# A change to a kernel

A Trainium2 kernel in Tile. Each change is traced through the code before it is run; then its result is given, and at the end why.

## The inputs

From the reference program:

~~~python
kernel_name = 'mk_adj_resnorm_d4_adj_128_860c49'
~~~

The reference program's inputs, by name, type and shape:

~~~text
x: float32 [2708, 128]
adj: float32 [2708, 2708]
L1_gnn_msg_w: float32 [128, 256]
L1_gnn_msg_b: float32 [128]
L1_gnn_upd_w: float32 [128, 256]
L1_gnn_upd_b: float32 [128]
L1_gnn_ln_w: float32 [128]
L1_gnn_ln_b: float32 [128]
L2_gnn_W: float32 [128, 128]
L2_gnn_b: float32 [128]
L2_gnn_gamma: float32 [128]
L2_gnn_beta: float32 [128]
L3_gnn_w1: float32 [4, 128, 128]
L3_gnn_w2: float32 [4, 128, 128]
L3_gnn_a: float32 [4, 128]
L3_gnn_Wlin: float32 [4, 128, 128]
L3_gnn_w: float32 [512, 128]
~~~

## The kernel

This version passes the check below. Parts that the changes do not touch are left out, as marked.

~~~python
from contextlib import ExitStack
import concourse.bass as bass
import concourse.tile as tile
from concourse import mybir
from concourse.bass import ds
from concourse.masks import make_identity
from concourse._compat import with_exitstack
FP = mybir.dt.float32
AF = mybir.ActivationFunctionType
ALU = mybir.AluOpType
AX = mybir.AxisListType
PSUM = bass.MemoryType.PSUM
P = 128
N = 2708
D = 128
NFULL = N // P
NREM = N - NFULL * P
NBLK = NFULL + 1
# ... lines 19 to 33 left out
GROUPS = [(0, SPLIT), (SPLIT, NBLK)]
# ... lines 35 to 49 left out
TAKEN = [0, 1, 2, NFULL, *range(3, 19), 20, 19]
# ... lines 51 to 80 left out
):
    nc = tc.nc
    const = ctx.enter_context(tc.tile_pool(name="const", bufs=1))
    ident = const.tile([P, P], FP, name="ident")
    make_identity(nc, ident)
    x_nat = const.tile([P, NBLK, D + 1], FP, name="x_nat")
    nc.gpsimd.memset(x_nat[:, NFULL, :], 0.0)
    nc.gpsimd.memset(x_nat[:, :, D : D + 1], 1.0)
    for b0, b1 in ((0, 3), (3, NFULL)):
        nc.scalar.dma_start(
            x_nat[:, b0:b1, 0:D], x[b0 * P : b1 * P, :].rearrange("(b p) d -> p b d", p=P)
        )
    nc.scalar.dma_start(x_nat[0:NREM, NFULL, 0:D], x[NFULL * P : N, :])
    xs = x_nat[:, :, 0:D]
    def column(pool, src, name):
        t = pool.tile([P, 1], FP, name=name)
        nc.scalar.dma_start(t, src.unsqueeze(1))
# ... lines 98 to 102 left out
    def over_blocks(row):
        return row.unsqueeze(1).to_broadcast((P, NBLK, D))
    def layernorm(pool, h, dst):
        red = pool.tile([P, NBLK], FP, name="ln_red")
        rstd = pool.tile([P, NBLK], FP, name="ln_rstd")
        sq = pool.tile([P, NBLK, D], FP, name="ln_sq")
        nc.vector.tensor_reduce(red, h, AX.X, ALU.add)
        nc.vector.tensor_scalar(red, red, 1.0 / D, None, ALU.mult)
        nc.vector.tensor_tensor(
            h, h, red.unsqueeze(2).to_broadcast((P, NBLK, D)), ALU.subtract
        )
        nc.scalar.activation(sq, h, AF.Square)
        nc.vector.tensor_reduce(rstd, sq, AX.X, ALU.add)
# ... lines 116 to 118 left out
        nc.vector.tensor_tensor(
            dst, h, rstd.unsqueeze(2).to_broadcast((P, NBLK, D)), ALU.mult
        )
    turn = [0]
    def evacuate(dst, src):
# ... lines 124 to 126 left out
        else:
            nc.scalar.copy(dst, src)
    def transposed_x(pool, psum):
        xt = pool.tile([P, N], FP, name="xt")
        for c0, cw in CHUNKS:
            pt = psum.tile([P, 512], FP, name="pt_x", tag="pt")
            for o in range(0, cw, P):
                n = min(P, cw - o)
                nc.tensor.transpose(
                    pt[:, o : o + n], x_nat[0:n, (c0 + o) // P, 0:D], ident[0:n, 0:n]
                )
            evacuate(xt[:, c0 : c0 + cw], pt[:, 0:cw])
        return xt
    def transposed_weight(pool, psum, src, name):
        raw = pool.tile([P, P], FP, name="raw_w", tag="raw_w", bufs=2)
        nc.scalar.dma_start(raw, src)
        pt = psum.tile([P, 512], FP, name="pt_w", tag="pt")
        nc.tensor.transpose(pt[:, 0:P], raw, ident)
        t = pool.tile([P, P], FP, name=name)
        nc.vector.tensor_copy(t, pt[:, 0:P])
        return t
    def transpose_rows(psum, dst, rows, n):
        for c0, cw in CHUNKS:
            pt = psum.tile([P, 512], FP, name="pt_r", tag="pt")
            pv = pt.rearrange("p (b i) -> p b i", i=P)
            full = cw // P
            for o in range(0, cw, P):
                k = min(P, cw - o)
                nc.tensor.transpose(
                    pv[0:k, o // P, 0:n], rows[0:n, c0 + o : c0 + o + k], ident[0:n, 0:n]
                )
            b0 = c0 // P
            if full:
                evacuate(dst[:, b0 : b0 + full, 0:n], pv[:, 0:full, 0:n])
            if cw % P:
                evacuate(dst[0 : cw % P, b0 + full, 0:n], pv[0 : cw % P, full, 0:n])
    keep = ctx.enter_context(tc.tile_pool(name="keep", bufs=1))
    tables = ctx.enter_context(tc.tile_pool(name="tables", bufs=1, space=bass.MemoryType.DRAM))
# ... lines 165 to 171 stand in the diff
    RW = HD + D + HEADS
    t2_dram = tables.tile([NBLK * P, RW], FP, name="t2_dram")
    ls = keep.tile([P, NBLK, LW], FP, name="ls")
    idx = keep.tile([P, NBLK, SLOTS], I32, name="idx")
    perm = keep.tile([P, NBLK], I32, name="perm")
    flag = keep.tile([P, 1], I32, name="flag")
    wrong = keep.tile([P, NBLK, 5], FP, name="wrong")
    nc.gpsimd.memset(wrong, 0.0)
    lists3 = keep.tile([P, 6, LW], FP, name="lists3")
    nc.gpsimd.memset(lists3, 0.0)
    idx3 = keep.tile([P, CHUNK3[NB3]], I32, name="idx3")
    val3 = keep.tile([P, CHUNK3[NB3]], FP, name="val3")
    rank = keep.tile([P, NBLK], I32, name="rank")
    node3 = keep.tile([P, NB3, 2], FP, name="node3")
    nc.gpsimd.memset(node3, 0.0)
    to3 = keep.tile([P, NB3], I32, name="to3")
    in32 = keep.tile([P, 1], FP, name="in32")
    wrong3 = keep.tile([P, NB3], FP, name="wrong3")
    nc.gpsimd.memset(wrong3, 0.0)
    ones = keep.tile([P, P], FP, name="ones")
    nc.gpsimd.memset(ones, 1.0)
    def natural(dram, b0, b1):
        return dram[b0 * P : b1 * P, :].rearrange("(b p) w -> p b w", p=P)
    def gather(dst, table, index):
# ... lines 196 to 237 left out
    def deviation(small, n, count, h, sums, newton=True):
        var = small.tile([P, 4], FP, name="ln_var")
        junk = small.tile([P, D], BF, name="ln_junk")
        nc.vector.tensor_scalar(sums, sums, -1.0 / D, None, ALU.mult)
        for j in range(count):
            nc.scalar.activation(
                junk[0:n], h[:, j, :], AF.Square, bias=sums[:, j : j + 1],
# ... lines 245 to 255 left out
    def normalised(small, n, count, h, sums, dst, newton=True):
        var = deviation(small, n, count, h, sums, newton)
        for j in range(count):
            nc.vector.tensor_scalar(
                dst[:, j, :], h[:, j, :], sums[:, j : j + 1], var[0:n, j : j + 1],
                ALU.add, ALU.mult,
            )
    def quads():
        parts = [(b, 4) for b in range(0, 20, 4)] + [(20, 1), (21, 1)]
        return [(b, c, BLOCKS[b + c - 1][1]) for b, c in parts]
    graph = ExitStack()
    own_ps = graph.enter_context(tc.tile_pool(name="own_ps", bufs=1, space=PSUM))
    def banks(name):
        return [bank.tile([P, 512], FP, name=f"{name}{i}", tag="bank") for i in range(6)]
    with ExitStack() as layer:
        ring = layer.enter_context(tc.tile_pool(name="ring", bufs=RING))
        work = layer.enter_context(tc.tile_pool(name="work", bufs=1))
        small = layer.enter_context(tc.tile_pool(name="small", bufs=2))
# ... lines 274 to 276 left out
        sums_ps = part.enter_context(tc.tile_pool(name="sums_ps", bufs=7, space=PSUM))
# ... lines 278 to 284 left out
        for t in (k1, k2):
            nc.gpsimd.memset(t[:, NFULL, :], 0.0)
# ... lines 287 to 301 left out
        def weight(src, name):
            raw = small.tile([P, P], FP, name="raw_w")
            nc.sync.dma_start(raw, src)
            pt = own_ps.tile([P, 512], FP, name="pt_w", tag="own")
            nc.tensor.transpose(pt[:, 0:P], raw, ident)
            t = work.tile([P, P], FP, name=name)
            nc.scalar.copy(t, pt[:, 0:P])
            return t
        accs0 = [sums_ps.tile([P, 512], FP, name=f"acc0_{i}", tag="bank") for i in range(7)]
        def acc_parts(jb):
            if jb == NFULL:
# ... lines 313 to 325 left out
        def count_and_sum(b, rows):
            r0, n = BLOCKS[b]
            for jb in sorted(range(NBLK), key=lambda jb: (jb != b, b == 0 or jb != NFULL, jb)):
# ... lines 329 to 396 left out
        def ranking(g):
            b0, b1 = GROUPS[g]
            nb, rows = b1 - b0, min(N, b1 * P) - b0 * P
            key = small.tile([P, nb], FP, name=f"key{g}", bufs=1)
            nkey = small.tile([P, nb], FP, name=f"nkey{g}", bufs=1)
            nc.vector.tensor_scalar(
                nkey, node[:, b0:b1], -1.0, float(b0 * P + rows - 1), ALU.mult, ALU.add
            )
            nc.vector.scalar_tensor_tensor(
                key, cnt[:, b0:b1], 2048.0, nkey, ALU.mult, ALU.add
            )
            nc.vector.tensor_scalar(nkey, key, -1.0, None, ALU.mult)
            pk = own_ps.tile([P, 512], FP, name="pk", tag="own")
            nc.tensor.transpose(pk[0:nb, 0:P], key, ident)
            key_t = small.tile([nb, P], FP, name=f"key_t{g}", bufs=1)
            nc.scalar.copy(key_t, pk[0:nb, 0:P])
            nc.scalar.dma_start(key_dram[b0:b1, :], key_t)
            key_row = work.tile([P, SPLIT, P], FP, name="key_row")
            nc.scalar.dma_start(key_row[:, 0:nb, :], key_dram[b0:b1, :].partition_broadcast(P))
# ... lines 416 to 423 left out
        def ranked(g):
            b0, b1 = GROUPS[g]
            rows = min(N, b1 * P) - b0 * P
            nc.vector.tensor_scalar(
                rank[:, b0:b1], above[g], 0.5, 0.5 * (rows - 1) + b0 * P, ALU.mult, ALU.add
            )
        def lists(b0, b1):
            nb = b1 - b0
# ... lines 432 to 436 left out
            v1 = k1[:, b0:b1, 0 : SLOTS - 1]
            for at, of in ((0, diag), (SLOTS, node), (2 * SLOTS, cnt), (2 * SLOTS + 1, node)):
                nc.scalar.copy(rows[:, :, at], of[:, b0:b1])
            nc.vector.tensor_copy(code, k2[:, b0:b1, 0 : SLOTS - 1])
# ... lines 441 to 455 left out
        def place(b0, b1, rows):
            for b in range(b0, b1):
# ... lines 458 to 460 left out
                for before in placing if b < SPLIT else []:
                    tc.declare_no_dep(
                        did, before, query=mybir.DependencyQuery.ANY_SYNC,
                        reason="each row has a place of its own",
                    )
                placing.append(did)
        def sorted_lists(g):
            b0, b1 = GROUPS[g]
            full = min(b1, NFULL)
            parts = [(b0, full, P)] + ([(NFULL, NBLK, NREM)] if b1 > full else [])
# ... lines 471 to 498 left out
        def spread(b, po, c0):
# ... lines 500 to 502 left out
            for i, k0 in enumerate((0, SLOTS)):
                part = mine.tile([P, g, c], FP, name=f"spread{g}", tag="spread", bufs=2)
                nc.vector.tensor_tensor(
                    part,
                    lists3[:, b % 6, k0 : k0 + c].unsqueeze(1).to_broadcast((P, g, c)),
                    of_row[g].unsqueeze(2).to_broadcast((P, g, c)),
# ... lines 509 to 538 left out
        for g in KINDS:
# ... lines 540 to 544 left out
            of_row[g] = keep.tile([P, g], FP, name=f"of_row{g}")
# ... lines 546 to 548 left out
            of_chunk[g] = keep.tile([P, j, 4], FP, name=f"of_chunk{g}")
            nc.vector.tensor_tensor(
                of_chunk[g], w.unsqueeze(2).to_broadcast((P, j, 4)),
                four.unsqueeze(1).to_broadcast((P, j, 4)), ALU.mult,
# ... lines 553 to 561 left out
        for i in range(RING):
            take(taken.pop(0))
            if i == 1:
                line = adj[0:1, 0:1]
                for b0, count, n in ((0, NFULL, P), (NFULL, 1, NREM)):
# ... lines 567 to 580 left out
        lnb = row_on_all(work, ln_b, "lnb")
        w2_l2 = work.tile([P, D], FP, name="w2_l2")
        nc.scalar.dma_start(w2_l2, l2_w)
        for b in range(SPLIT):
            run(extract(b, rows_of[b]))
            if b == SPLIT - 1:
                run(place(7, SPLIT, lists(7, SPLIT)))
            for _ in range(2 if b == 2 else 1):
                if taken:
                    take(taken.pop(0))
            if b == 7:
                ranking(0)
            if b == SPLIT - 2:
                nc.vector.tensor_scalar(wrong[:, :, 4], diag, 0.0, None, ALU.is_lt)
                ranked(0)
                run(place(0, 7, lists(0, 7)))
        deg = work.tile([P, 24], FP, name="deg")
        zero = work.tile([P, 24], FP, name="deg_zero")
        nc.vector.memset(deg, 1.0)
        for k in range(7):
            nc.vector.tensor_copy(
                deg[:, 3 * k : 3 * k + 3],
                accs0[k][:, 0 : 3 * (D + 1)].rearrange("p (j e) -> p j e", e=D + 1)[:, :, D],
            )
# ... lines 605 to 610 stand in the diff
        nc.vector.tensor_scalar(zero, zero, -1.0, 1.0, ALU.mult, ALU.add)
        nc.vector.tensor_tensor(deg, deg, zero, ALU.mult)
        brief = part.enter_context(tc.tile_pool(name="brief", bufs=3))
        def layer0(b0, count, n):
            h = brief.tile([P, 4, D], FP, name="h0", bufs=5)
            sums = brief.tile([P, 4], FP, name="sums0", bufs=5)
            var = brief.tile([P, 4], FP, name="var0", bufs=5)
            for j in range(count):
                jb = b0 + j
                k, c0, f0, f1 = acc_parts(jb)[0]
                f1 = min(f1, D)
                two = f1 < D
                nc.vector.scalar_tensor_tensor(
                    h[0:n, j, 0:f1], accs0[k][0:n, c0 : c0 + f1], deg[0:n, jb : jb + 1],
                    xs[0:n, jb, 0:f1], ALU.mult, ALU.add,
                    **({} if two else {"accum_out": sums[0:n, j : j + 1]}),
                )
                if two:
                    nc.vector.scalar_tensor_tensor(
                        h[0:n, j, f1:D], tails[0:n, 0:3], deg[0:n, jb : jb + 1],
                        xs[0:n, jb, f1:D], ALU.mult, ALU.add,
                    )
                    nc.vector.tensor_reduce(sums[0:n, j : j + 1], h[0:n, j, :], AX.X, ALU.add)
            sums, v = sums[0:n, 0:count], var[0:n, 0:count]
            nc.vector.tensor_scalar(sums, sums, -1.0 / D, None, ALU.mult)
            for j in range(count):
                junk = small.tile([P, D], BF, name="ln_junk")
                nc.scalar.activation(
                    junk[0:n], h[0:n, j, :], AF.Square, bias=sums[:, j : j + 1],
                    accum_out=v[:, j : j + 1],
                )
            yield
            nc.vector.tensor_scalar(v, v, 1.0 / D, EPS, ALU.mult, ALU.add)
# ... lines 644 to 653 stand in the diff
            yield
# ... lines 655 to 661 stand in the diff
            pm = sums_ps.tile([P, 4, D], FP, name="pm_d", tag="bank")
            for j in range(count):
                nc.tensor.matmul(
# ... lines 665 to 681 stand in the diff
                        did, before, query=mybir.DependencyQuery.ANY_SYNC,
                        reason="each row has a place of its own",
                    )
                known.append(did)
        known = [0]
        running = []
        ranking(1)
        for quad in [(NFULL, 1, NREM), *quads()[:-1]]:
            running.append(layer0(*quad))
            for steps in reversed(list(running)):
                if next(steps, "done") == "done":
                    running.remove(steps)
        ranked(1)
        known[0] = 1
        while running:
            for steps in reversed(list(running)):
                if next(steps, "done") == "done":
                    running.remove(steps)
        sorted_lists(0)
        part.close()
        hand.close()
        msgs = layer.enter_context(tc.tile_pool(name="msgs", bufs=5))
        mine = layer.enter_context(tc.tile_pool(name="mine", bufs=2))
        bank = graph.enter_context(tc.tile_pool(name="bank", bufs=6, space=PSUM))
        tail_ps = graph.enter_context(tc.tile_pool(name="tail_ps", bufs=1, space=PSUM))
        xw = xs
        def own_row(b):
            n = BLOCKS[b][1]
# ... lines 710 to 716 stand in the diff
            n, kk = BLOCKS[b][1], CAPS[b]
            po = own_ps.tile([P, 512], FP, name="own", tag="own")
            x_st, s_ps = mine.tile([P, P], FP, name="x_st"), po[:, P : 2 * P]
            acc = (po[:, 0:P], po[:, 3 * P : 4 * P])
            nc.tensor.transpose(po[:, 0:n], x_s[0:n, 1, :], ident[0:n, 0:n])
            nc.scalar.copy(x_st[:, 0:n], po[:, 0:n])
            nc.tensor.matmul(s_ps[0:n], lhsT=x_st[:, 0:n], rhs=ws_t, start=True, stop=False)
            nc.tensor.matmul(
                s_ps[0:n], lhsT=ones[0:1, 0:n], rhs=msgb[0:1, :], start=False, stop=True
            )
            parts = mine.tile([P, 2, D], FP, name="parts")
            def weigh(k, m):
                last = acc[k % 2][0:n]
                to = parts[0:n, k % 2, :] if k >= kk - 1 else last
                v = ls[0:n, b, k : k + 1]
                if k < 2:
                    nc.vector.tensor_scalar(to, m, v, None, ALU.mult)
                else:
                    nc.vector.scalar_tensor_tensor(to, m, v, last, ALU.mult, ALU.add)
            mk = x_s[0:n, 0, :]
            nc.vector.tensor_tensor(mk, mk, s_ps[0:n], ALU.add)
            nc.scalar.activation(mk, mk, AF.Gelu)
            weigh(0, mk)
            for c0, c1 in chunks_of(kk):
# ... lines 741 to 745 left out
                nc.vector.tensor_tensor(
                    mk, mk, s_ps[0:n].unsqueeze(1).to_broadcast((n, kc, D)), ALU.add
# ... lines 748 to 754 left out
        def update(b, x_s, x_st, parts):
            n = BLOCKS[b][1]
            tp = tail_ps.tile([P, 512], FP, name="tail")
            for i in range(2):
                nc.tensor.matmul(
                    tp[:, 0:n], lhsT=parts[0:n, i, :], rhs=ident[0:n, 0:n],
# ... lines 761 to 765 left out
            nc.scalar.copy(agg_t[:, 0:n], tp[:, 0:n])
            pn = tp[0:n, P : 2 * P]
            nc.tensor.matmul(pn, lhsT=x_st[:, 0:n], rhs=u1_t, start=True, stop=False)
            nc.tensor.matmul(pn, lhsT=ones[0:1, 0:n], rhs=updb[0:1, :], start=False, stop=False)
# ... lines 770 to 772 left out
            sums = mine.tile([P, 2], FP, name="sums1")
            h, s0, s1 = new[0:n, 0, :], sums[0:n, 0:1], sums[0:n, 1:2]
# ... lines 775 to 785 left out
            nc.tensor.transpose(tp[:, 256 : 256 + n], x_n[0:n, 0, :], ident[0:n, 0:n])
            x_nt = mine.tile([P, P], FP, name="x_nt")
            nc.scalar.copy(x_nt[:, 0:n], tp[:, 256 : 256 + n])
            px = tp[0:n, 384:512]
            nc.tensor.matmul(px, lhsT=x_nt[:, 0:n], rhs=w2_l2, start=True, stop=True)
            nc.scalar.copy(xw[0:n, b, :], px)
        def transposed(b, rows, cleared=False):
            r0, n = BLOCKS[b]
            junk = work.tile([P, N], I8, name="junk")
            nc.scalar.activation(
                junk[0:n, :], rows[0:n, :], AF.Relu, scale=-1.0,
                accum_out=wrong[0:n, b, 0:1],
            )
            if cleared:
                back = small.tile([P, P], FP, name="back")
                nc.scalar.activation(back, ident, AF.Copy, scale=diag[:, b : b + 1])
            for j0 in range(0, NBLK, 4):
                count = min(4, NBLK - j0)
                pt = bank.tile([P, 4, P], FP, name="pt_a", tag="bank")
                at = small.tile([P, 4, P], FP, name="at_sb", bufs=3)
                full = min(count, NFULL - j0)
                for j in range(count):
                    c0, m = BLOCKS[j0 + j]
                    if cleared and j0 + j == b:
                        for i, part in enumerate((rows[0:n, c0 : c0 + m], back[0:n, 0:m])):
                            nc.tensor.matmul(
                                pt[0:m, j, 0:n], lhsT=part, rhs=ident[0:n, 0:n],
                                start=(i == 0), stop=(i == 1),
                            )
                    else:
                        nc.tensor.transpose(
                            pt[0:m, j, 0:n], rows[0:n, c0 : c0 + m], ident[0:n, 0:n]
                        )
                for a, e, m in ((0, full, P), (full, count, NREM)):
                    if e > a:
                        nc.scalar.copy(at[0:m, a:e, 0:n], pt[0:m, a:e, 0:n])
                        q0 = (j0 + a) * P
                        nc.sync.dma_start(
                            at_dram[q0 : q0 + (e - a - 1) * P + m, r0 : r0 + n].rearrange(
                                "(b p) i -> p b i", p=m
                            ),
                            at[0:m, a:e, 0:n],
                        )
        accs2 = []
# ... lines 830 to 841 stand in the diff
                    rhs=xw[0:n, b, :],
                    start=(k == 0 and ib % 4 == 0),
                    stop=(k == NBLK - 1 and ib in (3, 7, 11, 15, 19, 20)),
                )
        def searched_again(b):
            rows, (r0, n) = load(b), BLOCKS[b]
            clear_diagonal(rows[0:n, r0 : r0 + n], n)
            return rows
        rows_of[NFULL] = searched_again(NFULL)
        again = list(range(SPLIT))
        ahead = own_row(0)
        left = list(range(SPLIT, NBLK))
        for i, b in enumerate(TURNS):
            if i == SPLIT - 2:
                sorted_lists(1)
            x_s, ahead = ahead, own_row(TURNS[i + 1]) if i + 1 < NBLK else None
            three = beside3(i)
            if i == 2 or i == SPLIT + 1:
                for b3 in beside3(i + 1):
                    load3(b3)
            for b3 in beside3(i + 2) if three or beside3(i + 1) else []:
                load3(b3)
            x_st, agg = messages(b, x_s, three)
            for _ in range(2 if i < 1 else 1):
# ... lines 866 to 878 left out
            if i == 11:
                accs2.extend(banks("acc2_"))
# ... lines 881 to 884 left out
        nc.vector.tensor_tensor(wrong[:, :, 1], wrong[:, :, 1], cnt, ALU.subtract)
        nc.vector.tensor_scalar(wrong[0:NREM, :, 2], high[0:NREM, :], HIGH, None, ALU.is_ge)
        nc.vector.tensor_scalar(
            wrong[:, 0:NFULL, 2], high[:, 0:NFULL], HIGH, None, ALU.is_ge
# ... lines 889 to 893 left out
            accum_out=odd_sum,
        )
        odd3 = work.tile([P, 1], FP, name="odd3")
        nc.vector.tensor_reduce(odd3, wrong3, AX.X, ALU.add)
        nc.vector.tensor_tensor(odd_sum, odd_sum, odd3, ALU.add)
        pw = tail_ps.tile([P, 512], FP, name="pw", tag="tail")
        nc.tensor.matmul(pw[:, 0:1], lhsT=ones, rhs=odd_sum, start=True, stop=True)
        nc.vector.tensor_copy(flag, pw[:, 0:1])
    layer3 = ExitStack()
    ready = layer3.enter_context(tc.tile_pool(name="ready", bufs=1))
    with ExitStack() as layer:
        work = layer.enter_context(tc.tile_pool(name="bn", bufs=1))
        small = layer.enter_context(tc.tile_pool(name="bn_small", bufs=2))
        hb = work.tile([P, NBLK, D], FP, name="hb")
        x2 = work.tile([P, NBLK, D], FP, name="x2")
        nc.sync.dma_start(x2[:, 0:NFULL, :], natural(x2_dram, 0, NFULL))
        nc.sync.dma_start(x2[0:NREM, NFULL, :], x2_dram[NFULL * P : N, :])
        a_all = keep.tile([P, HEADS, D], FP, name="a_all")
        nc.scalar.dma_start(a_all, att.partition_broadcast(P))
        w1_sb = keep.tile([P, HEADS, D], FP, name="w1_s")
        nc.scalar.dma_start(w1_sb, w1.rearrange("h k o -> k h o"))
        w2_sb = work.tile([P, HEADS, D], FP, name="w2_s")
        nc.scalar.dma_start(w2_sb, w2.rearrange("h k o -> k h o"))
        w_a1 = keep.tile([P, HEADS], FP, name="w_a1")
# ... lines 918 to 951 stand in the diff
        nc.vector.reciprocal(scale, scale)
        nc.vector.tensor_tensor(scale, scale, gamma_row, ALU.mult)
        jrow = ready.tile([P, 8], I32, name="jrow")
        nc.gpsimd.iota(jrow, pattern=[[1, 8]], base=0, channel_multiplier=0)
        copies, same, alike, mask = {}, {}, {}, {}
        def masks(g):
            c, js = P // g, 32 // g
            e = g * c
            row_of = small.tile([P, e], I32, name=f"row_of{g}", tag="row_of", bufs=2)
            nc.gpsimd.iota(row_of, pattern=[[1, g], [0, c]], base=0, channel_multiplier=0)
            start = small.tile([P, g], I32, name=f"start{g}", tag="start", bufs=2)
            nc.gpsimd.iota(start, pattern=[[-c, g]], base=0, channel_multiplier=1)
            first = small.tile([P, 8], FP, name="first", bufs=2)
            nc.vector.tensor_scalar(first, jrow, float(-g), in32, ALU.mult, ALU.add)
            copies[g] = ready.tile([P, js, e], FP, name=f"copies{g}")
            for j in range(js):
                nc.vector.tensor_scalar(
                    copies[g][:, j, :], row_of, first[:, j : j + 1], None, ALU.is_equal
                )
            alike[g] = ready.tile([P, e], FP, name=f"alike{g}")
            nc.vector.tensor_reduce(
                alike[g], copies[g].rearrange("p j e -> p e j"), AX.X, ALU.add
            )
            after = small.tile([P, g], FP, name=f"after{g}", tag="after", bufs=2)
            count = small.tile([P, 1], FP, name="count", bufs=2)
# ... lines 977 to 987 left out
        for b0, count, n in quads():
            h = hb[0:n, b0 : b0 + count]
            nc.vector.tensor_tensor(h, h, broad(scale, n, count), ALU.mult)
            nc.vector.tensor_tensor(h, h, broad(beta_row, n, count), ALU.add)
            nc.vector.scalar_tensor_tensor(h, h, 0.2, h, ALU.mult, ALU.max)
            sums = small.tile([P, 4], FP, name="sums2")
            for j in range(count):
                nc.vector.scalar_tensor_tensor(
                    hb[0:n, b0 + j, :], hb[0:n, b0 + j, :], 1.0, x2[0:n, b0 + j, :],
                    ALU.mult, ALU.add, accum_out=sums[0:n, j : j + 1],
                )
            normalised(
                small, n, count, h, sums[0:n, 0:count], xs[0:n, b0 : b0 + count, :],
# ... lines 1001 to 1007 left out
            for b in range(b0, b0 + count):
                did = scatter(x3_dram, rank[0:n, b : b + 1], xs[0:n, b, :])
                for before in sent:
                    tc.declare_no_dep(
                        did, before, query=mybir.DependencyQuery.ANY_SYNC,
                        reason="each row has a place of its own",
                    )
                sent.append(did)
            pt = bank.tile([P, 512], FP, name="pt_x3", tag="bank")
            for j in range(count):
                nc.tensor.transpose(
                    pt[:, j * P : j * P + n], xs[0:n, b0 + j, :], ident[0:n, 0:n]
                )
            xt = small.tile([P, 512], FP, name="xt3")
            nc.scalar.copy(xt[:, 0:w], pt[:, 0:w])
            for j in range(count):
                at = slice(j * P, j * P + n)
                pm = bank.tile([P, 512], FP, name="pm_t", tag="bank")
                nc.tensor.matmul(pm[0:n], lhsT=xt[:, at], rhs=w2_sb, start=True, stop=True)
# ... lines 1027 to 1031 left out
                nc.scalar.copy(row[0:n], pm[0:n])
# ... lines 1033 to 1040 left out
    with ExitStack() as layer:
        work = layer.enter_context(tc.tile_pool(name="s3", bufs=1))
        mine = layer.enter_context(tc.tile_pool(name="s3_mine", bufs=2))
        got = layer.enter_context(tc.tile_pool(name="s3_got", bufs=GOT))
        small = layer.enter_context(tc.tile_pool(name="s3_small", bufs=3))
# ... lines 1046 to 1048 left out
        ps_t = layer.enter_context(tc.tile_pool(name="s3_ps_t", bufs=1, space=PSUM))
        ps_m = layer.enter_context(tc.tile_pool(name="s3_ps_m", bufs=1, space=PSUM))
# ... lines 1051 to 1056 left out
        for hd in range(HEADS):
            raw = small.tile([P, P], FP, name="raw_wl")
            nc.scalar.dma_start(raw, wlin[hd])
            pt = ps_t.tile([P, 512], FP, name="pt_wl", tag="pt")
            nc.tensor.transpose(pt[:, 0:P], raw, ident)
            t = work.tile([P, P], FP, name=f"wlin_s{hd}")
            nc.vector.tensor_copy(t, pt[:, 0:P])
# ... lines 1064 to 1074 left out
        def chosen(w):
            if w == 32:
                return ident
            if w not in picks:
                picks[w] = work.tile([P, 4 * w], FP, name=f"pick{w}")
                nc.scalar.copy(
                    picks[w].rearrange("p (r w) -> p r w", r=4),
                    ident.rearrange("p (r w) -> p r w", r=4)[:, :, 0:w],
# ... lines 1083 to 1093 left out
        own, closing, finishing, preparing, wide, sums_of = {}, [], [], [], [], {}
        few = ps_m.tile([P, 512], FP, name="few_ps")
# ... lines 1096 to 1099 left out
        def wide_bank(name):
            while wide:
                yield
            wide.append(ps_t.tile([P, 512], FP, name=name, tag="pt"))
        def own_terms(b):
            g, jj = BLOCKS3[b]
            e, q = g * (P // g), 4 * jj
            x_o = own[b][0]
            nc.tensor.transpose(turn_ps, x_o, ident)
            yield
            x_ot = mine.tile([P, P], FP, name="x_ot")
            nc.scalar.copy(x_ot, turn_ps)
# ... lines 1112 to 1118 left out
            nc.scalar.copy(x1, p1)
            wide.clear()
            al = mine.tile([P, 32, HEADS], FP, name="al")
            nc.vector.tensor_tensor(
                al[:, 0:q, :],
                own_ps3.unsqueeze(1).to_broadcast((P, q, HEADS)),
                of_chunk[g].rearrange("p j r -> p (j r)")[:, 0:q].unsqueeze(2).to_broadcast(
# ... lines 1126 to 1136 left out
            nc.scalar.copy(
                al_e[0:e, 0:q, :].rearrange("p q h -> p (q h)"), term_ps[0:e, 0 : q * HEADS]
            )
            own[b] = (x_o, x1, al_e)
        def repeated(b, j, g4):
# ... lines 1142 to 1145 left out
            for r in range(4):
                rows = slice(32 * r, 32 * r + 32)
                nc.tensor.matmul(
                    z3[0:e, r, :] if r < 3 else z1[0:e],
                    lhsT=copies[g][rows, j, :], rhs=own[b][1][rows, :],
                    start=True, stop=r < 3, skip_group_check=r == 3,
                )
            nc.tensor.matmul(
                z1[0:e], lhsT=ident[0:e, 0:e], rhs=g4[0:e, 3, 0:HD],
# ... lines 1155 to 1164 left out
        def products(e, g4, count):
            z = g4[0:e, 0:count, 0:HD]
            nc.vector.scalar_tensor_tensor(
                z, z, 0.0, a_ps[0:e].unsqueeze(1).to_broadcast((e, count, HD)), ALU.max, ALU.mult
# ... lines 1169 to 1177 left out
        def rest(b, js, g4s, sc):
            g, jj = BLOCKS3[b]
            x_o, _, al = own[b]
# ... lines 1181 to 1187 left out
            nc.scalar.activation(s, s, AF.Tanh, scale=0.125)
            nc.scalar.activation(s, s, AF.Exp, scale=8.0)
            yield
            c0 = CHUNK3[b] + 4 * js[0]
            nc.vector.tensor_tensor(
                s, s, val3[0:e, c0 : c0 + k].unsqueeze(2).to_broadcast((e, k, HEADS)), ALU.mult
# ... lines 1194 to 1204 left out
            nc.vector.tensor_tensor(
                wm[0:e, 0:k],
                mask[g][0:e].unsqueeze(1).unsqueeze(3).to_broadcast((e, k, g, HEADS)),
                s.unsqueeze(2).to_broadcast((e, k, g, HEADS)),
# ... lines 1209 to 1224 left out
        def finish(b, po, x_o):
# ... lines 1226 to 1228 left out
            nc.scalar.copy(
# ... lines 1230 to 1241 left out
            nc.scalar.activation(lin[:, :, 0:n], pl[:, :, 0:n], AF.Copy, scale=0.01)
# ... lines 1243 to 1264 left out
            for b0, b1 in TOGETHER3:
                if b1 - 1 == b:
                    yield from normalised3(b0, b1)
        def normalised3(b0, b1):
            sums, v = sums3[:, b0:b1], var3[:, b0:b1]
            nc.vector.tensor_scalar(sums, sums, -1.0 / D, None, ALU.mult)
            yield
            for b in range(b0, b1):
                n = 4 * BLOCKS3[b][0] * BLOCKS3[b][1]
                junk = small.tile([P, D], FP, name="ln_junk")
                nc.scalar.activation(
                    junk[0:n], y[0:n, b, :], AF.Square, bias=sums3[0:n, b : b + 1],
# ... lines 1277 to 1280 left out
            for _ in rsqrt(small, P, b1 - b0, v):
                pass
            yield
            for b in range(b0, b1):
# ... lines 1285 to 1296 left out
        def prepare(b):
            own[b] = (own_rows(b),)
# ... lines 1299 to 1301 left out
        quads = [(b, j) for b, (_, jj) in enumerate(BLOCKS3) for j in range(jj)]
        gathered = {}
        def fetch(i):
            b, j = quads[i]
# ... lines 1306 to 1312 left out
        ahead = repeated(*quads[0], gathered[0])
        for i, (b, j) in enumerate(quads):
# ... lines 1315 to 1324 left out
            if i + 1 < len(quads):
# ... lines 1326 to 1330 left out
            if i + 1 < len(quads):
                while quads[i + 1][0] not in own or len(own[quads[i + 1][0]]) < 3:
                    step()
                ahead = repeated(*quads[i + 1], gathered[i + 1])
# ... lines 1335 to 1346 left out
    def dense_layers():
        nc.scalar.dma_start(
            x_nat[:, 0:NFULL, 0:D], x[0 : NFULL * P, :].rearrange("(b p) d -> p b d", p=P)
        )
        nc.scalar.dma_start(x_nat[0:NREM, NFULL, 0:D], x[NFULL * P : N, :])
        with ExitStack() as layer:
# ... lines 1353 to 1355 left out
            psum = layer.enter_context(tc.tile_pool(name="l0_ps", bufs=4, space=PSUM))
            h = work.tile([P, NBLK, D], FP, name="h0")
            nc.gpsimd.memset(h[:, NFULL, :], 0.0)
            for e0 in range(0, N, 2 * P):
                ew = min(2 * P, N - e0)
                panel = panels.tile([P, NBLK, 2 * P], FP, name="panel")
                nc.sync.dma_start(
                    panel[:, 0:NFULL, 0:ew],
                    adj[0 : NFULL * P, e0 : e0 + ew].rearrange("(b p) e -> p b e", p=P),
                )
                nc.sync.dma_start(panel[0:NREM, NFULL, 0:ew], adj[NFULL * P : N, e0 : e0 + ew])
                for o in range(0, ew, P):
# ... lines 1368 to 1378 left out
                    deg = small.tile([P, 4], FP, name="deg")
                    nc.vector.tensor_copy(deg[0:m, 0:1], acc[0:m, D : D + 1])
                    nc.vector.tensor_scalar(
                        deg[0:m, 1:2], deg[0:m, 0:1], 0.0, None, ALU.is_equal
                    )
                    nc.vector.tensor_scalar(
                        deg[0:m, 2:3], deg[0:m, 1:2], -1.0, 1.0, ALU.mult, ALU.add
                    )
                    nc.vector.tensor_tensor(
                        deg[0:m, 3:4], deg[0:m, 0:1], deg[0:m, 1:2], ALU.add
                    )
                    nc.vector.reciprocal(deg[0:m, 3:4], deg[0:m, 3:4])
                    nc.vector.tensor_tensor(
                        deg[0:m, 3:4], deg[0:m, 3:4], deg[0:m, 2:3], ALU.mult
                    )
                    nc.vector.scalar_tensor_tensor(
                        h[0:m, eb, :],
                        acc[0:m, 0:D],
                        deg[0:m, 3:4],
# ... lines 1398 to 1402 left out
        with ExitStack() as layer:
            work = layer.enter_context(tc.tile_pool(name="l1", bufs=1))
            dram = layer.enter_context(
                tc.tile_pool(name="l1_dram", bufs=1, space=bass.MemoryType.DRAM)
# ... lines 1407 to 1410 left out
            with ExitStack() as part:
                prep = part.enter_context(tc.tile_pool(name="l1_prep", bufs=1))
                psum = part.enter_context(tc.tile_pool(name="l1_ps0", bufs=4, space=PSUM))
# ... lines 1414 to 1424 left out
                nc.gpsimd.memset(d_nat[:, NFULL, :], 0.0)
                for b, (r0, n) in enumerate(BLOCKS):
                    pm = psum.tile([P, 2, D], FP, name="pm", tag="pm")
                    nc.tensor.matmul(
                        pm[0:n, 0, :], lhsT=xt[:, r0 : r0 + n], rhs=ws_t, start=True, stop=True
                    )
                    nc.tensor.matmul(
                        pm[0:n, 1, :], lhsT=xt[:, r0 : r0 + n], rhs=wd_t, start=True, stop=True
                    )
                    nc.vector.tensor_tensor(s_nat[0:n, b, :], pm[0:n, 0, :], msgb[0:n, :], ALU.add)
                    nc.vector.tensor_copy(d_nat[0:n, b, :], pm[0:n, 1, :])
                nc.sync.dma_start(
                    s_dram[0 : NFULL * P, :].rearrange("(b p) d -> p b d", p=P),
                    s_nat[:, 0:NFULL, :],
                )
                nc.sync.dma_start(s_dram[NFULL * P : N, :], s_nat[0:NREM, NFULL, :])
            with ExitStack() as part:
                loads = part.enter_context(tc.tile_pool(name="l1_loads", bufs=2))
                pair = part.enter_context(tc.tile_pool(name="l1_pair", bufs=5))
                psum = part.enter_context(tc.tile_pool(name="l1_ps1", bufs=2, space=PSUM))
# ... lines 1445 to 1452 left out
                def message_block(rows, cols, n):
                    quads = 4 if n == P else 1
                    per = n // quads
# ... lines 1456 to 1458 left out
                    nc.gpsimd.memset(adj_t[:, NFULL, :], 0.0)
                    transpose_rows(psum, adj_t, adj_rows, n)
                    acc = psum.tile([P, D], FP, name="acc1")
                    s_rows = s_dram[rows, :].rearrange("(q r) d -> q r d", q=quads)
                    nz = 0
                    for r0 in range(0, per, RC):
                        s_all = loads.tile([P, 4, RC, D], FP, name="s_all")
                        nc.sync.dma_start(
                            s_all[:, 0:quads],
                            s_rows[:, r0 : r0 + RC, :].partition_broadcast(P),
                        )
                        for r in range(r0, r0 + RC):
                            ms, ws = [], []
                            for q in range(quads):
# ... lines 1473 to 1488 left out
                            for b in range(NBLK):
                                for q in range(quads):
# ... lines 1491 to 1498 left out
                with tc.For_i(0, NFULL, UNROLL) as ib:
                    for u in range(UNROLL):
                        span = ds((ib + u) * P, P)
                        message_block(span, span, P)
                message_block(
                    slice(NFULL * P, N), slice(NFULL * D, NFULL * D + D), NREM
                )
            with ExitStack() as part:
                tail = part.enter_context(tc.tile_pool(name="l1_tail", bufs=1))
                psum = part.enter_context(tc.tile_pool(name="l1_ps2", bufs=3, space=PSUM))
                new = tail.tile([P, NBLK, D], FP, name="new")
                nc.gpsimd.memset(new[:, NFULL, :], 0.0)
                for b, (r0, n) in enumerate(BLOCKS):
                    pt = psum.tile([P, 512], FP, name="pt_a", tag="pt")
                    nc.tensor.transpose(pt[:, 0:n], agg[0:n, b, :], ident[0:n, 0:n])
                    agg_t = tail.tile([P, P], FP, name="agg_t", bufs=3)
                    nc.scalar.copy(agg_t[:, 0:n], pt[:, 0:n])
# ... lines 1516 to 1530 left out
        with ExitStack() as layer:
# ... lines 1532 to 1538 left out
            psum = layer.enter_context(tc.tile_pool(name="l2_ps", bufs=3, space=PSUM))
            with ExitStack() as part:
# ... lines 1541 to 1543 left out
                xw = work.tile([P, NBLK, D], FP, name="xw")
                for b, (r0, n) in enumerate(BLOCKS):
                    pm = psum.tile([P, 512], FP, name="pm2", tag="acc2", bufs=2)
                    nc.tensor.matmul(
                        pm[0:n, 0:D], lhsT=xt[:, r0 : r0 + n], rhs=w_sb, start=True, stop=True
                    )
                    evacuate(xw[0:n, b, :], pm[0:n, 0:D])
                for c0, cw in CHUNKS:
# ... lines 1552 to 1558 left out
                    for b, (j0, k) in enumerate(BLOCKS):
                        pt = psum.tile([P, 512], FP, name="pt2", tag="pt")
                        for o, n, t in rows:
                            nc.tensor.transpose(
                                pt[0:k, o : o + n], t[0:n, j0 : j0 + k], ident[0:n, 0:n]
                            )
                        a_t = cols_pool.tile([P, 512], FP, name="a_t")
                        evacuate(a_t[0:k, 0:cw], pt[0:k, 0:cw])
                        nc.tensor.matmul(
                            acc[:, 0:cw],
                            lhsT=xw[0:k, b, :],
# ... lines 1570 to 1576 left out
            with ExitStack() as part:
                tail = part.enter_context(tc.tile_pool(name="l2_tail", bufs=1))
                mean = tail.tile([P, 1], FP, name="bn_mean")
                var = tail.tile([P, 1], FP, name="bn_var")
                sq = tail.tile([P, N], FP, name="bn_sq")
                nc.vector.tensor_reduce(mean, h_t, AX.X, ALU.add)
                nc.vector.tensor_scalar(mean, mean, 1.0 / N, None, ALU.mult)
                nc.vector.tensor_scalar(h_t, h_t, mean, None, ALU.subtract)
                nc.scalar.activation(sq, h_t, AF.Square)
                nc.vector.tensor_reduce(var, sq, AX.X, ALU.add)
# ... lines 1587 to 1593 left out
                nc.gpsimd.memset(h[:, NFULL, :], 0.0)
                for b, (r0, n) in enumerate(BLOCKS):
                    pt = psum.tile([P, 512], FP, name="pt_h", tag="pt")
                    nc.tensor.transpose(pt[0:n, 0:D], h_t[:, r0 : r0 + n], ident)
                    nc.vector.tensor_tensor(h[0:n, b, :], pt[0:n, 0:D], xs[0:n, b, :], ALU.add)
                layernorm(tail, h, xs)
        with ExitStack() as layer:
            work = layer.enter_context(tc.tile_pool(name="l3", bufs=1))
            y = work.tile([P, NBLK, D], FP, name="y")
            nc.gpsimd.memset(y[:, NFULL, :], 0.0)
# ... lines 1604 to 1612 left out
            with ExitStack() as part:
                prep = part.enter_context(tc.tile_pool(name="l3_prep", bufs=1))
                psum = part.enter_context(tc.tile_pool(name="l3_ps0", bufs=3, space=PSUM))
# ... lines 1616 to 1629 left out
                for hd in range(HEADS):
                    for c0, cw in CHUNKS:
                        pm = psum.tile([P, 512], FP, name="pm3")
                        nc.tensor.matmul(
                            pm[:, 0:cw],
# ... lines 1635 to 1639 left out
                        evacuate(x2t[:, hd, c0 : c0 + cw], pm[:, 0:cw])
            with ExitStack() as part:
# ... lines 1642 to 1646 left out
                ps_t = part.enter_context(tc.tile_pool(name="l3_ps_t", bufs=1, space=PSUM))
                y_flat = y.rearrange("p b d -> p (b d)")
                nrelu = [0]
                def scores(state, hd, finish_before):
                    n, quads, per = state["n"], state["quads"], state["per"]
# ... lines 1652 to 1655 left out
                    for c, (c0, cw) in enumerate(CHUNKS):
                        for q in range(quads):
# ... lines 1658 to 1664 left out
                    for r in range(per):
# ... lines 1666 to 1668 left out
                        for q in range(quads):
# ... lines 1670 to 1681 left out
                        for c, (c0, cw) in enumerate(CHUNKS):
                            for q in range(quads):
# ... lines 1684 to 1691 left out
                    for c, (c0, cw) in enumerate(CHUNKS):
                        nc.scalar.activation(
# ... lines 1694 to 1697 left out
                            scale=0.125,
                        )
                    nc.scalar.activation(p[0:n, :], p[0:n, :], AF.Exp, scale=8.0)
                    nc.vector.tensor_tensor(p[0:n, :], p[0:n, :], state["adj"][0:n, :], ALU.mult)
                    return p
                def attend(state, hd, p):
# ... lines 1704 to 1719 left out
                    pt = ps_t.tile([P, 512], FP, name="pt_o", tag="pt")
                    nc.tensor.transpose(pt[:, 0:n], o[0:n, :], ident[0:n, 0:n])
                    o_t = small.tile([P, P], FP, name="o_t")
                    nc.vector.tensor_copy(o_t[:, 0:n], pt[:, 0:n])
# ... lines 1724 to 1731 left out
                        py = ps_t.tile([P, 512], FP, name="py", tag="po")
# ... lines 1733 to 1741 left out
                def begin(rows, cols, n):
                    quads = 4 if n == P else 1
# ... lines 1744 to 1772 left out
                    return {
                        "n": n, "quads": quads, "per": n // quads, "adj": adj_rows,
# ... lines 1775 to 1784 left out
                with tc.For_i(0, NFULL, UNROLL) as ib:
                    spans = [ds((ib + u) * P, P) for u in range(UNROLL)]
                    attention_blocks([(s, s, P) for s in spans])
                attention_blocks(
                    [(slice(NFULL * P, N), slice(NFULL * D, NFULL * D + D), NREM)]
                )
            with ExitStack() as part:
                tail = part.enter_context(tc.tile_pool(name="l3_tail", bufs=1))
                nc.vector.tensor_tensor(y, y, xs, ALU.add)
                layernorm(tail, y, y)
                nc.sync.dma_start(
                    out[0 : NFULL * P, :].rearrange("(b p) d -> p b d", p=P), y[:, 0:NFULL, :]
                )
                nc.sync.dma_start(out[NFULL * P : N, :], y[0:NREM, NFULL, :])
# ... lines 1799 to 1834 left out
~~~

## The check

Each version is built for the chip and then run in the instruction-level simulator with its race detector on. The run must end, and the outputs must be finite and agree with the reference within bounds. A version can fail by a data race, a semaphore race, a deadlock, NaN or inf, wrong values, a read of memory that it has not written, or a refusal by the build. The simulator fills memory that was never written with NaN and refuses most reads of bytes that still belong to an earlier tile. Tile gives a tile its slot at its first write; tiles of one tag take their slots in the order in which the code first writes them, while other ready work may be reordered; a deadlock over slots is found when the kernel is built.

## Change 1, to the kernel above

~~~diff
--- before.py
+++ after.py
@@ -165,7 +165,8 @@
     key_dram = tables.tile([NBLK, P], FP, name="key_dram")
     lists_dram = tables.tile([NBLK * P, LW], FP, name="lists_dram")
     d_dram = tables.tile([NBLK * P, D], FP, name="d_dram")
-    dx_dram = tables.tile([NBLK * P, 2 * D], FP, name="dx_dram")
+    DX = 2 * D + 1
+    dx_dram = tables.tile([NBLK * P, DX], FP, name="dx_dram")
     at_dram = tables.tile([NBLK * P, N], FP, name="at_dram")
     x2_dram = tables.tile([NBLK * P, D], FP, name="x2_dram")
     x3_dram = tables.tile([NBLK * P, D], FP, name="x3_dram")
@@ -605,6 +606,8 @@
         tails = work.tile([P, 4], FP, name="tails")
         nc.vector.tensor_copy(tails[0:NREM], accs0[1][0:NREM, 3 * (D + 1) : 3 * (D + 1) + 4])
         nc.vector.tensor_copy(deg[0:NREM, NFULL : NFULL + 1], tails[0:NREM, 3:4])
+        column_sums = work.tile([P, 24], FP, name="column_sums")
+        nc.vector.tensor_copy(column_sums, deg)
         nc.vector.tensor_scalar(zero, deg, 0.0, None, ALU.is_equal)
         nc.vector.tensor_tensor(deg, deg, zero, ALU.add)
         nc.vector.reciprocal(deg, deg)
@@ -644,10 +647,10 @@
             nc.scalar.activation(v, v, AF.Sqrt)
             yield
             nc.vector.reciprocal(v, v)
-            dx = brief.tile([P, count, 2, D], FP, name=f"dx{count}", bufs=3 if count > 1 else 2)
+            dx = brief.tile([P, count, DX], FP, name=f"dx{count}", bufs=3 if count > 1 else 2)
             for j in range(count):
                 nc.vector.tensor_scalar(
-                    dx[0:n, j, 1, :], h[0:n, j, :], sums[:, j : j + 1], v[:, j : j + 1],
+                    dx[0:n, j, D : 2 * D], h[0:n, j, :], sums[:, j : j + 1], v[:, j : j + 1],
                     ALU.add, ALU.mult,
                 )
             w = (count - 1) * P + n
@@ -655,7 +658,7 @@
             pt = sums_ps.tile([P, 512], FP, name="pt_x1", tag="bank")
             for j in range(count):
                 nc.tensor.transpose(
-                    pt[:, j * P : j * P + n], dx[0:n, j, 1, :], ident[0:n, 0:n]
+                    pt[:, j * P : j * P + n], dx[0:n, j, D : 2 * D], ident[0:n, 0:n]
                 )
             xt = brief.tile([P, 512], FP, name="xt1")
             nc.scalar.copy(xt[:, 0:w], pt[:, 0:w])
@@ -665,17 +668,20 @@
                     pm[0:n, j, :], lhsT=xt[:, j * P : j * P + n], rhs=wd_t, start=True, stop=True
                 )
             yield
-            nc.scalar.copy(dx[0:n, :, 0, :], pm[0:n, 0:count])
+            nc.scalar.copy(dx[0:n, :, 0:D], pm[0:n, 0:count])
+            nc.gpsimd.tensor_copy(
+                dx[0:n, :, 2 * D : DX], column_sums[0:n, b0 : b0 + count].unsqueeze(2)
+            )
             nc.sync.dma_start(
                 d_dram[b0 * P : b0 * P + w, :].rearrange("(b p) w -> p b w", p=n),
-                dx[0:n, :, 0, :],
+                dx[0:n, :, 0:D],
             )
             while b0 + count > SPLIT and 1 not in known:
                 yield
             for j in range(count):
                 did = scatter(
                     dx_dram, rank[0:n, b0 + j : b0 + j + 1],
-                    dx[0:n, j].rearrange("p t d -> p (t d)"),
+                    dx[0:n, j, :],
                 )
                 for before in known[1:]:
                     tc.declare_no_dep(
@@ -710,7 +716,7 @@
             x_s = mine.tile([P, 2, D], FP, name="x_s", bufs=3)
             nc.sync.dma_start(
                 x_s[0:n],
-                dx_dram[b * P : b * P + n, :].rearrange("p (t d) -> p t d", t=2),
+                dx_dram[b * P : b * P + n, 0 : 2 * D].rearrange("p (t d) -> p t d", t=2),
             )
             return x_s
         def messages(b, x_s, three):
@@ -830,12 +836,29 @@
         b_row = row_on_all(keep, l2_b, "b_row")
         gamma_row = row_on_all(keep, gamma, "gamma_row")
         beta_row = row_on_all(keep, beta, "beta_row")
+        column_sum = keep.tile([P, NBLK], FP, name="column_sum")
+        for b0, b1, n in ((0, NFULL, P), (NFULL, NBLK, NREM)):
+            nc.sync.dma_start(
+                column_sum[0:n, b0:b1],
+                dx_dram[b0 * P : b0 * P + (b1 - b0 - 1) * P + n, 2 * D : DX].rearrange(
+                    "(b p) o -> p (b o)", p=n
+                ),
+            )
         def layer2(k):
             b, n = TURNS[k], BLOCKS[TURNS[k]][1]
             at = ring.tile([P, N], FP, name="at_rows", tag="rows")
             gather(at[0:n, :], at_dram, perm[0:n, b : b + 1])
+            weighed = small.tile([P, P], FP, name="weighed", bufs=1)
+            nc.scalar.activation(
+                weighed[0:n], ones[0:n], AF.Copy, scale=column_sum[0:n, b : b + 1]
+            )
             for ib in range(NBLK) if k == 0 else ORDER:
                 i0, m = BLOCKS[ib]
+                if ib == 21:
+                    nc.tensor.matmul(
+                        accs2[5][:, 2 * D : 3 * D], lhsT=weighed[0:n], rhs=xw[0:n, b, :],
+                        start=False, stop=False,
+                    )
                 nc.tensor.matmul(
                     accs2[ib // 4][0:m, (ib % 4) * D : (ib % 4 + 1) * D],
                     lhsT=at[0:n, i0 : i0 + m],
@@ -918,34 +941,30 @@
         w_a2 = work.tile([P, HEADS], FP, name="w_a2")
         def broad(row, n, count):
             return row[0:n].unsqueeze(1).to_broadcast((n, count, D))
-        ps_m = own_ps.tile([P, 512], FP, name="ps_m", tag="own")
         ps_v = tail_ps.tile([P, 512], FP, name="ps_v", tag="tail")
+        mean = work.tile([P, D], FP, name="bn_mean")
+        scale = work.tile([P, D], FP, name="bn_scale")
+        shift = work.tile([P, D], FP, name="bn_shift")
+        nc.vector.scalar_tensor_tensor(
+            mean, accs2[5][:, 2 * D : 3 * D], 1.0 / N, b_row, ALU.mult, ALU.add
+        )
+        nc.vector.tensor_tensor(shift, b_row, mean, ALU.subtract)
         for b0, count, n in quads():
             a = accs2[b0 // 4].rearrange("p (j d) -> p j d", d=D)[0:n, b0 % 4 : b0 % 4 + count]
-            nc.vector.tensor_tensor(hb[0:n, b0 : b0 + count], a, broad(b_row, n, count), ALU.add)
-            for b in range(b0, b0 + count):
+            h = hb[0:n, b0 : b0 + count]
+            sq = small.tile([P, 4, D], FP, name="bn_sq")
+            nc.vector.tensor_tensor(h, a, broad(shift, n, count), ALU.add)
+            nc.scalar.activation(sq[0:n, 0:count], h, AF.Square)
+            for j in range(count):
                 nc.tensor.matmul(
-                    ps_m[:, 0:D], lhsT=ones[0:n, :], rhs=hb[0:n, b, :],
-                    start=(b == 0), stop=(b == NBLK - 1),
+                    ps_v[:, 0:D], lhsT=ones[0:n, :], rhs=sq[0:n, j, :],
+                    start=(b0 + j == 0), stop=(b0 + j == NBLK - 1),
                 )
         for w, wa in ((w2_sb, w_a2), (w1_sb, w_a1)):
             prod = small.tile([P, HEADS, D], FP, name="w_prod")
             nc.vector.tensor_tensor(prod, w, a_all, ALU.mult)
             nc.vector.tensor_reduce(wa, prod, AX.X, ALU.add)
             nc.vector.tensor_scalar(wa, wa, 0.01, None, ALU.mult)
-        mean = work.tile([P, D], FP, name="bn_mean")
-        scale = work.tile([P, D], FP, name="bn_scale")
-        nc.vector.tensor_scalar(mean, ps_m[:, 0:D], 1.0 / N, None, ALU.mult)
-        for b0, count, n in quads():
-            h = hb[0:n, b0 : b0 + count]
-            sq = small.tile([P, 4, D], FP, name="bn_sq")
-            nc.vector.tensor_tensor(h, h, broad(mean, n, count), ALU.subtract)
-            nc.scalar.activation(sq[0:n, 0:count], h, AF.Square)
-            for j in range(count):
-                nc.tensor.matmul(
-                    ps_v[:, 0:D], lhsT=ones[0:n, :], rhs=sq[0:n, j, :],
-                    start=(b0 + j == 0), stop=(b0 + j == NBLK - 1),
-                )
         sent = []
         nc.vector.tensor_scalar(scale, ps_v[:, 0:D], 1.0 / N, EPS, ALU.mult, ALU.add)
         nc.scalar.activation(scale, scale, AF.Sqrt)
~~~

### Trace

1. Diff by hunk.
   - H1: `DX = 2 * D + 1` = 257, and `dx_dram` becomes [2816, 257].
   - H2: new `column_sums` [P, 24] in `work`, copied from `deg`.
   - H3, H4: `dx` becomes [P, count, 257]; the features sit at `D : 2 * D` for the vector write and the transpose.
   - H5: ScalarE copy to `0:D`, new GpSimd copy to column 256, scatter of `dx[0:n, j, :]`.
   - H6: `own_row` reads columns 0:256.
   - H7: `column_sum` [P, 22] in `keep` with two DMAs; `weighed` (`small`, bufs=1); a matmul into `accs2[5]` columns 256:384.
   - H8: `ps_m` and its 22 matmuls are removed; the mean comes from PSUM; `shift` is added; centring and squaring move into the first `quads()` loop.

2. Constants. 2708 = 21·128 + 20, so NFULL = 21, NREM = 20, NBLK = 22. `quads()` gives (0,4), ..., (16,4), (20,1), (21,1), with n = 128 except 20 for the last.

3. Who fills `column_sums`? `nc.vector.memset(deg, 1.0)` writes all 24 columns. k = 0..6 overwrites columns 3k to 3k+2, that is 0..20. Column 21 takes `tails[0:NREM, 3:4]` on 20 rows. The copy comes after that and before `nc.vector.tensor_tensor(deg, deg, zero, ALU.add)`, so it holds raw sums rather than reciprocals. Every byte of the source is written.

4. `dx` coverage. Column ranges 0:128 (ScalarE from `pm`), 128:256 (VectorE) and 256 (GpSimd) make 257, on rows 0:n. The first call (21,1,20) reads `column_sums[0:20, 21:22].unsqueeze(2)`, shape [20,1,1], against `dx[0:20, :, 256:257]`, also [20,1,1]. A middle call (8,4,128) has [128,4,1] on both sides, and (20,1,128) has [128,1,1]. GpSimd touches only SBUF here, which is legal. The scatter follows all three writes in code, so Tile makes it wait for them. The source is 2-D [n,257] and matches the table width. The body of `scatter` is left out.

5. Does the `d_dram` store still match? It takes `dx[0:n, :, 0:D]`, [n, count, 128], from a row pitch of 257 elements. The last dimension is contiguous and addresses are multiples of 4 bytes. `own_row` takes 256 of 257 columns and splits them into t = 2, giving [n,2,128], the shape of `x_s[0:n]`.

6. Is `column_sum` read before the scatters land? The reads of `dx_dram` follow every scatter in code: the `while running` loop drains them before `part.close()`. `declare_no_dep` names only scatter-to-scatter pairs, so it removes no direct edge of the reader's own. Row b·128+p holds the node of that rank, and `"(b p) o -> p (b o)"` puts it at [p, b]. Case 1 covers rows 0:2688 into [128,21]. Case 2 covers 2688 + 0 + 20 = 2708 into [20,1]. Both shapes agree.

7. Is that access pattern legal? Merging b (step 32896, count 21) with o (count 1) is sound as addresses, since o is a unit dimension. The DMA then has a strided last dimension, which the Trainium skill's page on DMA bandwidth and descriptors describes as one descriptor per element, slow but working. 2688 elements over 16 engines is 168 each, far under 65,535. Whether the builder's rearrange folds a unit dimension, or wants a permission for such a DMA, is not in the printed lines; this stays a residual doubt.

8. `weighed`. `nc.scalar.activation(weighed[0:n], ones[0:n], AF.Copy, scale=column_sum[0:n, b : b + 1])` gives row p = c_p in all 128 columns. With b = 21, n = 20 and rows 0:20 are loaded. `ones` is memset in full. With bufs=1, turn k+1's activation waits for turn k's matmul, which precedes it in code and needs nothing from turn k+1. No cycle follows.

9. PSUM flags. On k = 0 the order is 0..21. At ib = 20, `start=(k == 0 and ib % 4 == 0)` holds with m = 128. By the Trainium skill's PSUM page, such a first matmul clears the written bits of the whole 2 KiB bank on the quadrants written, here all four. At ib = 21 the new matmul with start=False finds columns 256:384 clear on 128 partitions and overwrites. The old ib = 21 matmul then writes columns 128:256 on 20 partitions. Nothing starts bank 5 again. At k = 1, 10 and 21 the new matmul accumulates once per turn at ib = 21. ORDER is left out, but it must visit 21 for output block 21 to be complete; the stop at ib = 20 suggests that 21 comes before it. Columns 256:384 overlap neither 0:128 nor 128:256.

10. Is the sum the right mean? Output i is sum_j at[j,i]·xw[j] with at = adjᵀ, so the total over i is sum_j (sum_i adj[i,j])·xw[j]. Does `deg` sum over i? The dense path forms the same quantity, with the adj row as contraction and the column as output, and the ones column of `x_nat` supplies the sum. Could the cleared diagonal break equality? `transposed` adds `back` again when cleared, so `at_dram` holds the full matrix. Layer 0 needs full degrees as well, though its sum body is partly left out. Orders agree: `column_sum`, `xw` and `perm` are all indexed by rank.

11. H8 arithmetic. mean = total/N + b and shift = b − mean, so h = a + b − mean, as before. Squares are summed over 21 blocks of 128 and one of 20, with start at 0 and stop at 21. `scale` = var/N + EPS is unchanged. The mean instruction has one PSUM input and one SBUF input, which is legal on VectorE. `b_row` is on all partitions because `row_on_all` makes it.

12. Waits lost with `ps_m`: its tile waited for the last `own` tile, and nothing else read it. `accs2[0..5]` now have readers before `pt_x3` needs their slots. `bn_sq` rotates on two slots, and its readers are matmuls already in code. `mean` has no later printed reader that needs the old path.

13. Space. Before padding, growth is 96 B, 88 B, 512 B, 16 B per four-block `dx` buffer, 4 B per one-block `dx` buffer, and 512 B for `shift`, about 1.3 KiB at most and spread over different lifetimes. A total cannot be formed from the printed lines.

14. Weighing. No race, unwritten read or wrong formula was found. The riskiest new access is the matmul into unused columns of bank 5 with no start of its own, closed by ib = 20's full-height start just ahead on k = 0. Residual doubts are the builder's view of `"p (b o)"` and SBUF room. The forecast is a pass.

Verdict before the run: it passes the check (chance of passing: 79 in 100).

### Result

The version passed the check. It also gave the right result on a Trainium2 chip.

## Why change 1 passed

A near version read memory that it had not written, or went out of bounds:

~~~text
RuntimeError: Attempt to read data for sbuf tensor column_sum_1994 (id: 292) accessed memory that's partially uninitialized
~~~

From that version to this one:

~~~diff
--- before.py
+++ after.py
@@ -849,6 +849,8 @@
             at = ring.tile([P, N], FP, name="at_rows", tag="rows")
             gather(at[0:n, :], at_dram, perm[0:n, b : b + 1])
-            weighed = small.tile([P, P], FP, name="weighed")
-            nc.scalar.activation(weighed, ones, AF.Copy, scale=column_sum[:, b : b + 1])
+            weighed = small.tile([P, P], FP, name="weighed", bufs=1)
+            nc.scalar.activation(
+                weighed[0:n], ones[0:n], AF.Copy, scale=column_sum[0:n, b : b + 1]
+            )
             for ib in range(NBLK) if k == 0 else ORDER:
                 i0, m = BLOCKS[ib]
~~~

The easiest place to break is the short last block. `column_sum` is a new tile with no memset. Its loop loads `column_sum[0:n, b0:b1]`, with 128 rows for columns 0 to 20 but only NREM = 20 rows for column 21, so rows 20 to 127 of that column, 108 rows, are never written. The line that keeps it right is the activation on `weighed[0:n]`, `ones[0:n]` and `scale=column_sum[0:n, b : b + 1]`. With b = 21, n is 20 and it reads exactly the loaded rows.

The near version wrote all of `weighed` with `scale=column_sum[:, b : b + 1]`. For b = 21 that reads the 108 unwritten rows. The message names `column_sum` as "partially uninitialized", and this is the only read of it that the two versions differ in. The deciding rule, that an activation's per-partition scale must be written in every byte read, comes from the message and the stated check. The extra rows would not have reached the product, since the matmul takes `lhsT=weighed[0:n]`; the checker objects to the read itself.

The second risk is the matmul into columns 256:384 of `accs2[5]` without a start. By the PSUM page, the start at ib = 20 clears the whole bank on all four quadrants, so on k = 0 the first write there overwrites.

The trace in hindsight. The forecast was right. Step 8 decided it: for b = 21 only rows 0:20 are loaded and only those are read; step 9 closed the accumulation. Step 12 is false in "nothing else read it": the removed `nc.vector.tensor_scalar(mean, ps_m[:, 0:D], 1.0 / N, None, ALU.mult)` read `ps_m`, and it left together with the tile. Step 14 ranked the bank 5 matmul above the short column, where the near version failed. Steps 9 and 10 leaned on ORDER and on a partly left-out layer 0 body. The result settles the doubts in steps 7 and 13: the builder takes `"(b p) o -> p (b o)"`, and the space suffices. It also agrees with the column sums being the right weights.

To carry over. When a per-block column is loaded into a new tile without a memset and the last block is short, check that every later operand, a per-partition scale included, is sliced to that block's row count.
